# A change to a kernel

A Trainium2 kernel in raw Bass. Each change is traced through the code before it is run; then its result is given, and at the end why.

## The inputs

From the reference program:

~~~python
kernel_name = 'mk_vit_tower_d1_tok_img1024_r4_8afc2c'
~~~

The reference program's inputs, by name, type and shape:

~~~text
x: float32 [64, 3, 96, 96]
L0_tok_ln1_w: float32 [768]
L0_tok_ln1_b: float32 [768]
L0_tok_lin_w: float32 [768, 256]
L0_tok_lin_b: float32 [256]
L0_tok_ln2_w: float32 [256]
L0_tok_ln2_b: float32 [256]
L0_tok_pos_embedding: float32 [1, 37, 256]
L0_tok_cls_token: float32 [1, 1, 256]
L0_attn_Wq: float32 [256, 256]
L0_attn_bq: float32 [256]
L0_attn_Wk: float32 [256, 256]
L0_attn_bk: float32 [256]
L0_attn_Wv: float32 [256, 256]
L0_attn_bv: float32 [256]
L0_attn_Wo: float32 [256, 256]
L0_attn_bo: float32 [256]
L0_ffn_Wg: float32 [256, 1024]
L0_ffn_bg: float32 [1024]
L0_ffn_Wu: float32 [256, 1024]
L0_ffn_bu: float32 [1024]
L0_ffn_Wd: float32 [1024, 256]
L0_ffn_bd: float32 [256]
L0_ffn_Wq: float32 [256, 512]
L0_ffn_keys: float32 [4, 64, 2, 64]
L0_ffn_down_embed: float32 [1024, 256]
L0_ffn_up_embed: float32 [1024, 256]
~~~

## The kernel

This version passes the check below. Parts that the changes do not touch are left out, as marked.

~~~python
from contextlib import ExitStack
# ... lines 2 to 7 stand in the diff
AX = mybir.AxisListType.X
B, CH, IMG, P = 64, 3, 96, 16
NP_ = (IMG // P) ** 2
S = NP_ + 1
PD = P * P * CH
D = 256
H, DK = 16, 16
G = 3
R = G * S
C = R + 1
NA = -(-B // G)
KP = PD // 128
KD = D // 128
HC = H // KD
HB = H // 4
N = B * S
NB = -(-N // 128)
F = 1024
KF = F // 128
PH, NK, RET = 4, 64, 64
NE = 1024
XR = NE // NK
# ... lines 30 to 32 left out
def late(t, n):
    return not isinstance(t, int) or t >= n
# ... lines 35 to 40 left out
        body(t // 2, t % 2, lambda k, t=t: 0 <= t + k < n)
    with engine.Fori(lo // 2, hi // 2) as j:
        for u in (0, 1):
            body(j, u, lambda k: True)
    for t in range(hi, n + behind):
        body(t // 2, t % 2, lambda k, t=t: 0 <= t + k < n)
def tile_at(j, u, k):
    q = u + k
    return 2 * j + q, j + q // 2, q % 2
def vit_tower(nc, I, out, h1_dram):
    with ExitStack() as ctx:
        def sb(name, shape, dt=F32):
            return ctx.enter_context(nc.sbuf_tensor(name, shape, dt))
        def sem(name):
            return ctx.enter_context(nc.semaphore(name))
        ident = sb("ident", [128, 128])
# ... lines 57 to 63 stand in the diff
        lin_bias = sb("lin_bias", [C, D])
        ln2_w = sb("ln2_w", [C, D])
        pos = sb("pos", [C, D])
        pos_add = sb("pos_add", [C, D])
        wq = sb("wq", [128, KD, D])
        wk = sb("wk", [128, KD, D])
        wv = sb("wv", [128, KD, D])
        wo = sb("wo", [128, KD, D])
        bq = sb("bq", [128, KD])
        bk = sb("bk", [128, KD])
        bv = sb("bv", [C, D])
        bo = sb("bo", [C, D])
        mask_f = sb("mask_f", [4, 2 * C + 2 * HB * C])
        mask_b = sb("mask_b", [4, 2 * C + 2 * HB * C], BF16)
        sum_lhs = sb("sum_lhs", [C + 4, C], BF16)
        eps = sb("eps", [128, 1])
        mhalf = sb("mhalf", [128, 1])
        wg = sb("wg", [128, KD, F])
        wu = sb("wu", [128, KD, F])
        wd = sb("wd", [128, KF, D])
        bg = sb("bg", [128, KF])
        bu = sb("bu", [128, KF])
        bd = sb("bd", [128, D])
# ... lines 87 to 92 stand in the diff
        w_lin = sem("w_lin")
        w_a = sem("w_a")
        w_b = sem("w_b")
        w_b2 = sem("w_b2")
        const_f = sem("const_f")
        const_c = sem("const_c")
        mask_ready = sem("mask_ready")
        mask_moved = sem("mask_moved")
        rep_ready = sem("rep_ready")
# ... lines 102 to 107 stand in the diff
        phase_a_ready = sem("phase_a_ready")
        h1_stored = [sem("h1_stored0"), sem("h1_stored1")]
        h_loaded = [sem("h_loaded0"), sem("h_loaded1")]
        simw_ps = sem("simw_ps")
        simw_ready = sem("simw_ready")
        with ExitStack() as ca:
            def sa(name, shape, dt=F32):
# ... lines 115 to 120 stand in the diff
            st2 = sa("st2", [C, 2, 6])
            st3 = sa("st3", [C, 2, 6])
            mv1 = sa("mv1", [C, 2, 2])
            mv2 = sa("mv2", [C, 2, 2])
# ... lines 125 to 131 stand in the diff
            h = sa("h", [C, 2, D])
            hb = sa("hb", [C, 2, D])
            hn = sa("hn", [C, D])
            hnT = sa("hnT", [128, KD, C])
            qT = sa("qT", [128, KD, C])
            kT = sa("kT", [128, KD, C])
            qTb = sa("qTb", [128, KD, C], BF16)
            kTb = sa("kTb", [128, KD, C], BF16)
            headmask_b = sa("headmask_b", [128, HC, C], BF16)
            q_exp = sa("q_exp", [128, KD, HC, C])
            k_exp = sa("k_exp", [128, KD, HC, C], BF16)
            v_aug = sa("v_aug", [C, 2, H, DK + 1])
            mx = sa("mx", [C, H])
            diag = sa("diag", [C + 4, H, C], BF16)
            pT = sa("pT", [C, H, C])
            rden = sa("rden", [C, H])
            o = sa("o", [C, D])
            oT = sa("oT", [128, KD, C])
            h1 = sa("h1", [C, 2, D])
            ps_x = pa("ps_x", [128, 512])
            ps_y = pa("ps_y", [128, 512])
            ps_l = pa("ps_l", [128, 512])
            ps_o = pa("ps_o", [128, 512])
            ps_s = pa("ps_s", [128, 4, 512])
            x_loaded = [ctx.enter_context(nc.semaphore(f"x_loaded{u}")) for u in (0, 1)]
            st1_ready = sem("st1_ready")
            mv1_ready = sem("mv1_ready")
            st2_ready = sem("st2_ready")
            mv2_ready = sem("mv2_ready")
            st3_ready = sem("st3_ready")
            mv3_ready = sem("mv3_ready")
            ve_ready = [ctx.enter_context(nc.semaphore(f"ve_ready{k}")) for k in range(3)]
            rstd1_ready = sem("rstd1_ready")
            rstd2_ready = sem("rstd2_ready")
# ... lines 166 to 171 stand in the diff
            yn_ready = sem("yn_ready")
            yw_ready = sem("yw_ready")
            h_ready = sem("h_ready")
            hb_ready = sem("hb_ready")
            hn_ready = sem("hn_ready")
            hnT_ps = sem("hnT_ps")
            hnT_ready = sem("hnT_ready")
            k_ps = sem("k_ps")
            q_ps = sem("q_ps")
            kb_ready = sem("kb_ready")
            v_ps = sem("v_ps")
            qk_ready = sem("qk_ready")
            qb_ready = sem("qb_ready")
            kexp_ready = sem("kexp_ready")
            qexp_ready = sem("qexp_ready")
            v_ready = sem("v_ready")
# ... lines 188 to 228 left out
            def _(sp):
                def load_x(t, j, u):
                    if late(t, 2):
# ... lines 232 to 241 left out
                def body(j, u, has):
                    if has(4) and late(tile_at(j, u, 4)[0], 4):
# ... lines 244 to 274 left out
            def _(pool):
# ... lines 276 to 286 left out
                def body(j, u, has):
# ... lines 288 to 291 left out
                    if has(0):
                        t = tile_at(j, u, 0)[0]
                        for half in (0, 1):
                            heads = slice(half * H // 2, (half + 1) * H // 2)
# ... lines 296 to 308 left out
                    if has(1):
                        t, _, u1 = tile_at(j, u, 1)
                        if not late(t, 1):
                            pool.wait_ge(w_a, n_loads_a)
                        pool.wait_ge(h_ready, t + 1)
                        if late(t, 2):
                            pool.wait_ge(h1_ready, t - 1)
                        pool.tensor_tensor(hb[:, u1, :], h[:, u1, :], bo[:, :], ALU.add).then_inc(hb_ready, 1)
                steps(pool, body, NA, 3, 1)
            @block.vector
            def _(dve):
                dve.memset(v_aug[:, :, :, :], 1.0).then_inc(heads_ready, 1)
                def masks():
                    dve.wait_ge(w_lin, n_loads_lin)
                    dve.tensor_copy(ln1_b_rep[:, :, :],
                                    ln1_b[:, :].unsqueeze(2).to_broadcast([128, KP, C])).then_inc(rep_ready, 1)
                    dve.tensor_copy(mask_b[:, :], mask_f[:, :]).then_inc(mask_ready, 1)
                def fold_gain():
# ... lines 327 to 332 stand in the diff
                    dve.wait_ge(bias_ready, 1)
                def positions():
                    dve.wait_ge(w_b, n_loads_rows)
                    dve.tensor_tensor(pos_add[:, :], pos_add[:, :], pos[:, :], ALU.add).then_inc(pos_ready, 1)
                    dve.wait_ge(pos_ready, 1)
                def head_masks():
                    dve.wait_ge(w_a, n_loads_a)
                    dve.tensor_copy(headmask_b[:, :, :],
                                    headmask[:, :].unsqueeze(2).to_broadcast([128, HC, C])).then_inc(heads_ready, 1)
                    dve.wait_ge(heads_ready, 2)
                def aggregate(ready, mv, st, done, t, u):
                    if isinstance(t, int):
                        dve.wait_ge(ready, t + 1)
                    dve.bn_aggr(mv[:, u, :], st[:, u, :]).then_inc(done, 1)
                def normaliser(t, j, u):
                    if not isinstance(t, int):
# ... lines 349 to 364 left out
                def residual(t, j, u):
                    dve.wait_ge(wo_ps, t + 1)
                    dve.wait_ge(hb_ready, t + 1)
                    if late(t, 2):
# ... lines 369 to 374 left out
                    dve.bn_stats(st1[:, u, 0:6], xin[:, u, 0:PD // 2])
                    dve.bn_stats(st1[:, u, 6:12], xin[:, u, PD // 2:PD]).then_inc(st1_ready, 1)
                def norm1(t, j, u):
                    if not late(t, 1):
                        masks()
                    dve.wait_ge(rstd1_ready, t + 1)
                    if late(t, 2):
                        dve.wait_ge(xT_ps, t - 1)
                    dve.tensor_scalar(xn[:, u, :], xin[:, u, :], mv1[:, u, 0:1], rstd[:, 0, u:u + 1],
                                      ALU.subtract, ALU.mult).then_inc(xn_ready, 1)
                    if not late(t, 1):
                        fold_gain()
                def embed(t, j, u):
                    if not late(t, 1):
                        fold_bias()
                    dve.wait_ge(lin_ps, t + 1)
# ... lines 391 to 396 stand in the diff
                                      ALU.subtract, ALU.mult).then_inc(yn_ready, 1)
                def weigh(t, j, u):
                    if not late(t, 1):
                        positions()
                    if not isinstance(t, int):
                        dve.wait_ge(st1_ready, t + 3)
                    dve.wait_ge(yn_ready, t + 1)
                    dve.tensor_tensor(yw[:, :], yn[:, :], ln2_w[:, :], ALU.mult).then_inc(yw_ready, 1)
                def tokens(t, j, u):
                    dve.wait_ge(yw_ready, t + 1)
                    dve.tensor_tensor(h[:, u, :], yw[:, :], pos_add[:, :], ALU.add).then_inc(h_ready, 1)
                    dve.wait_ge(h_ready, t + 1)
                    dve.bn_stats(st3[:, u, :], h[:, u, :]).then_inc(st3_ready, 1)
                def norm3(t, j, u):
                    dve.wait_ge(rstd3_ready, t + 1)
                    dve.tensor_scalar(hn[:, :], h[:, u, :], mv3[:, u, 0:1], rstd[:, 2, u:u + 1],
                                      ALU.subtract, ALU.mult).then_inc(hn_ready, 1)
                def copy_hnT(t, j, u):
                    dve.wait_ge(hnT_ps, t + 1)
                    dve.tensor_copy(hnT[:, :, :],
                                    ps_y[:, 0:KD * C].rearrange("p (k c) -> p k c", k=KD)).then_inc(hnT_ready, 1)
                def expand(t, j, u):
                    if not late(t, 1):
# ... lines 420 to 432 left out
                                              headmask[:, :].unsqueeze(2).to_broadcast([128, HC, C]), ALU.mult)
                    i.then_inc(qexp_ready, 1)
                def body(j, u, has):
                    t1, u1 = tile_at(j, u, 1)[::2]
                    t3, u3 = tile_at(j, u, 3)[::2]
                    if has(1):
                        embed(*tile_at(j, u, 1))
                    if has(-1):
                        normaliser(*tile_at(j, u, -1))
                    if has(1):
                        aggregate(st2_ready, mv2, st2, mv2_ready, t1, u1)
                    if has(-1):
                        normalise(*tile_at(j, u, -1))
                    if has(0):
                        row_max(*tile_at(j, u, 0))
                    if has(1):
# ... lines 449 to 454 stand in the diff
                        aggregate(st1_ready, mv1, st1, mv1_ready, t3, u3)
                    if has(1):
                        tokens(*tile_at(j, u, 1))
                    if has(-1):
                        residual(*tile_at(j, u, -1))
                    if has(0) and not has(1):
# ... lines 461 to 466 stand in the diff
                        norm1(*tile_at(j, u, 3))
                    if has(1):
                        norm3(*tile_at(j, u, 1))
                        copy_hnT(*tile_at(j, u, 1))
                        expand(*tile_at(j, u, 1))
                steps(dve, body, NA, 3, 1)
            @block.scalar
            def _(act):
                def copy_xT(t, j, u):
# ... lines 476 to 484 stand in the diff
                                   ACT.Copy).then_inc(oT_ready, 1)
                def exp_scores(t, j, u):
                    for b in range(4):
                        act.wait_ge(st_ps, 4 * t + b + 1)
                        i = act.activation(pT[:, b * HB:(b + 1) * HB, :],
                                           ps_s[0:C, b, 0:HB * C].rearrange("p (h q) -> p h q", h=HB),
                                           ACT.Exp, scale=float(DK) ** -0.5)
                    i.then_inc(p_ready, 1)
                def copy_qk(t, j, u):
                    if not late(t, 1):
                        act.wait_ge(w_a, n_loads_a)
                    act.wait_ge(k_ps, t + 1)
                    if late(t, 1):
                        act.wait_ge(qexp_ready, t)
                    for c in range(KD):
                        i = act.activation(kTb[:, c, :], ps_x[:, c * C:(c + 1) * C], ACT.Identity,
                                           bias=bk[:, c:c + 1])
                    i.then_inc(kb_ready, 1)
                    for c in range(KD):
                        act.activation(kT[:, c, :], ps_x[:, c * C:(c + 1) * C], ACT.Identity,
                                       bias=bk[:, c:c + 1])
                    act.wait_ge(q_ps, t + 1)
                    for c in range(KD):
                        i = act.activation(qT[:, c, :], ps_y[:, c * C:(c + 1) * C], ACT.Identity,
                                           bias=bq[:, c:c + 1])
                    i.then_inc(qk_ready, 1)
                    act.wait_ge(qk_ready, t + 1)
                    act.activation(qTb[:, :, :], qT[:, :, :], ACT.Copy).then_inc(qb_ready, 1)
                def body(j, u, has):
                    if has(-1):
                        copy_oT(*tile_at(j, u, -1))
                    if has(2):
                        copy_xT(*tile_at(j, u, 2))
                    if has(0):
                        exp_scores(*tile_at(j, u, 0))
                    if has(1):
                        copy_qk(*tile_at(j, u, 1))
                for dst, src in loads_lin:
# ... lines 523 to 529 stand in the diff
                pe.wait_ge(rep_ready, 1)
                for k in range(KP):
                    i = pe.matmul(ps_o[0:C, 0:D], ln1_b_rep[:, k, :], lin_w[:, k, :], start=k == 0, stop=k == KP - 1)
                i.then_inc(bias_ps, 1)
                def transpose_x(t, j, u):
                    pe.wait_ge(xn_ready, t + 1)
                    if late(t, 2):
                        pe.wait_ge(qk_ready, t - 1)
                    for k in range(KP):
                        dst = ps_x[:, k * C:(k + 1) * C] if k < 4 else ps_y[:, (k - 4) * C:(k - 3) * C]
                        i = pe.transpose(dst, xn[:, u, k * 128:(k + 1) * 128], ident[0:C, 0:C])
                    i.then_inc(xT_ps, 1)
                def transpose_o(t, j, u):
                    pe.wait_ge(o_ready, t + 1)
                    for k in range(KD):
                        i = pe.transpose(ps_o[:, k * C:(k + 1) * C], o[:, k * 128:(k + 1) * 128], ident[0:C, 0:C])
                    i.then_inc(oT_ps, 1)
                def scores_for_max(t, j, u):
                    if not late(t, 1):
# ... lines 549 to 551 left out
                    if late(t, 1):
# ... lines 553 to 571 left out
                def transpose_hn(t, j, u, has_next):
                    if has_next:
                        pe.wait_ge(xT_ready, t + 2)
                    pe.wait_ge(hn_ready, t + 1)
                    for k in range(KD):
                        i = pe.transpose(ps_y[:, k * C:(k + 1) * C], hn[:, k * 128:(k + 1) * 128], ident[0:C, 0:C])
# ... lines 578 to 584 left out
                def project_v(t, j, u):
                    pe.wait_ge(hnT_ready, t + 1)
                    if not late(t, 1):
                        pe.wait_ge(w_a, n_loads_a)
                        pe.wait_ge(bias_ready, 1)
                    if late(t, 2):
# ... lines 591 to 594 left out
                def project(w, ps, m, done):
                    for k in range(KD):
                        i = pe.matmul(ps[:, m * C:(m + 1) * C], w[:, k, m * 128:(m + 1) * 128], hnT[:, k, :],
                                      start=k == 0, stop=k == KD - 1)
                    if m == KD - 1:
                        i.then_inc(done, 1)
                def fold_similarities():
                    pe.wait_ge(w_b2, 16 * len(loads_b))
                    for k, ps in ((0, ps_x), (1, ps_y)):
                        for n in range(2 * PH):
                            i = pe.matmul(ps[:, n * NK:(n + 1) * NK], wqf[:, n, k * 128:(k + 1) * 128],
                                          keys[:, n, :], start=True, stop=True)
                    i.then_inc(simw_ps, 1)
                def linear(t, k):
                    if k == 0:
                        pe.wait_ge(xT_ready, t + 1)
# ... lines 611 to 618 stand in the diff
                    if n == 0:
                        pe.wait_ge(p_ready, t + 1)
                        if has_next:
                            pe.wait_ge(v_ready, t + 2)
                        else:
                            pe.wait_ge(v_ready, t + 1)
                            pe.wait_ge(h1_ready, t)
                    i = pe.matmul(ps_o[0:C, n * (DK + 1):(n + 1) * (DK + 1)], pT[:, n, :],
                                  v_aug[:, u, n, :], start=True, stop=True)
                    if n == H - 1:
                        i.then_inc(pv_ps, 1)
                def body(j, u, has):
                    if has(0):
                        scores_for_max(*tile_at(j, u, 0))
                    if has(-1):
                        transpose_o(*tile_at(j, u, -1))
# ... lines 635 to 649 left out
                    if has(1):
                        project_v(*tile_at(j, u, 1))
                        for m in range(KD):
                            project(wk, ps_x, m, k_ps)
                    for k in range(2, KP):
                        if has(1) and k < 2 + KD:
                            project(wq, ps_y, k - 2, q_ps)
                        if has(2):
                            linear(t2, k)
                        if has(0):
                            for n in range((k - 2) * H // (KP - 2), (k - 1) * H // (KP - 2)):
                                weighted_values(t0, u, n, has(1))
                steps(pe, body, NA, 3, 1)
        with ExitStack() as cb:
            def sbb(name, shape, dt=F32):
                return cb.enter_context(nc.sbuf_tensor(name, shape, dt))
            def pb(name, shape):
                return cb.enter_context(nc.psum_tensor(name, shape, F32))
            hxb = sbb("hxb", [128, 2, D])
            stf = sbb("stf", [128, 2, 6])
            mvf = sbb("mvf", [128, 2, 2])
            vef = sbb("vef", [128, 1])
# ... lines 672 to 677 stand in the diff
            upp = sbb("upp", [128, 2, KF, 128])
            act_a = sbb("act_a", [128, KF, 128])
            hid = sbb("hid", [128, KF, 128])
            de_t = sbb("de_t", [128, NE // 128, 128])
            silu2 = sbb("silu2", [128, NE // 128, 128])
            top = sbb("top", [128, 2, PH, T8])
            grid = sbb("grid", [128, PH, T8, T8])
            best = sbb("best", [128, PH, T8])
            rel = sbb("rel", [128, PH, T8])
            erel = sbb("erel", [128, PH, T8])
            neg_m = sbb("neg_m", [128, PH])
            zsum = sbb("zsum", [128, PH])
            rz = sbb("rz", [128, PH])
            pair = sbb("pair", [128, PH, XR, NK])
            epair = sbb("epair", [128, PH, XR, NK])
            picked = sbb("picked", [128, PH])
            picked_sum = sbb("picked_sum", [128, 1])
            heads_one = sbb("heads_one", [128, 1])
            coef = sbb("coef", [128, 2, NE])
            wT = sbb("wT", [128, NE // 128, 128])
            res = sbb("res", [128, 2, D])
            ps_m = pb("ps_m", [128, 512])
            ps_out = pb("ps_out", [128, 512])
# ... lines 701 to 707 stand in the diff
                     "coef_ready half_ready sum_ready coefT_ps wT_ready out_ps res_ready "
                     "const_ready stored0 stored1").split()
            q = {n: cb.enter_context(nc.semaphore("b_" + n)) for n in names}
            stored = [q["stored0"], q["stored1"]]
            block = cb.enter_context(nc.Block())
            def rows_at(t):
                return N - 128 if isinstance(t, int) and t == NB - 1 else t * 128
            @block.sync
            def _(sp):
                def load_h(t, j, u):
                    if late(t, 2):
                        sp.wait_ge(q["hf_ready"], t - 1)
                        sp.wait_ge(q["hxb_ready"], t - 1)
                    sp.dma_start(hx[:, u, :], h1_dram[bass.ds(rows_at(t), 128), :]).then_inc(h_loaded[u], 16)
                def store(t, j, u):
                    sp.wait_ge(q["res_ready"], t + 1)
# ... lines 724 to 726 left out
                def body(j, u, has):
                    if has(3) and late(tile_at(j, u, 3)[0], 2):
# ... lines 729 to 735 left out
            def _(pool):
                pool.memset(heads_one[:, :], float(PH)).then_inc(q["const_ready"], 1)
                def body(j, u, has):
                    if has(1):
                        t, tj, tu = tile_at(j, u, 1)
                        pool.wait_ge(q["mvf_ready"], t + 1)
                        pool.tensor_tensor(vef[:, :], mvf[:, tu, 1:2], eps[:, :], ALU.add).then_inc(q["vef_ready"], 1)
                        pool.wait_ge(q["vef_ready"], t + 1)
                        pool.tensor_tensor(rstdf[:, tu:tu + 1], vef[:, :], mhalf[:, :],
                                           ALU.pow).then_inc(q["rstdf_ready"], 1)
                        if late(t, 2):
                            pool.wait_ge(q["res_ready"], t - 1)
                        pool.tensor_tensor(hxb[:, tu, :], hx[:, tu, :], bd[:, :], ALU.add).then_inc(q["hxb_ready"], 1)
                steps(pool, body, NB, 2, 1)
            @block.vector
            def _(dve):
                dve.wait_ge(q["const_ready"], 1)
                def stats(t, j, u):
                    dve.wait_ge(h_loaded[u], 16 * (j + 1))
                    if not isinstance(t, int):
                        dve.wait_ge(q["sims_ready"], t)
                    dve.bn_stats(stf[:, u, :], hx[:, u, :]).then_inc(q["stf_ready"], 1)
                def aggregate(t, j, u):
                    if isinstance(t, int):
                        dve.wait_ge(q["stf_ready"], t + 1)
                    dve.bn_aggr(mvf[:, u, :], stf[:, u, :]).then_inc(q["mvf_ready"], 1)
                def norm(t, j, u):
                    dve.wait_ge(q["rstdf_ready"], t + 1)
                    if late(t, 1):
# ... lines 765 to 770 stand in the diff
                    dve.wait_ge(q["e_tanh"], t + 1)
                    dve.scalar_tensor_tensor(silu2[:, :, :].rearrange("p a b -> p (a b)"),
                                             de_t[:, :, :].rearrange("p a b -> p (a b)"), 1.0,
                                             ps_e[:, :, :].rearrange("p a b -> p (a b)"),
                                             ALU.add, ALU.mult).then_inc(q["silu_ready"], 1)
                def top_keys(t, j, u):
                    if isinstance(t, int):
                        dve.wait_ge(q["sims_ready"], t + 1)
                    for p in range(2):
                        for n in range(PH):
                            i = dve.max(top[:, p, n, :], sims[:, u, p, n, :])
                    i.then_inc(q["top_ready"], 1)
                def top_pairs(t, j, u):
                    dve.wait_ge(q["top_ready"], t + 1)
                    dve.tensor_tensor(grid[:, :, :, :],
                                      top[:, 0, :, :].unsqueeze(3).to_broadcast([128, PH, T8, T8]),
                                      top[:, 1, :, :].unsqueeze(2).to_broadcast([128, PH, T8, T8]),
                                      ALU.add).then_inc(q["grid_ready"], 1)
                def best_pairs(t, j, u):
                    for n in range(PH):
                        i = dve.max(best[:, n, :], grid[:, n, :, :].rearrange("p a b -> p (a b)"))
                    i.then_inc(q["best_ready"], 1)
                def relative(t, j, u):
                    dve.wait_ge(q["best_ready"], t + 1)
                    dve.tensor_scalar(neg_m[:, :], best[:, :, 0], -1.0, None, ALU.mult).then_inc(q["negm_ready"], 1)
                    dve.tensor_tensor(rel[:, :, :], best[:, :, :],
                                      best[:, :, 0:1].to_broadcast([128, PH, T8]),
                                      ALU.subtract).then_inc(q["rel_ready"], 1)
# ... lines 799 to 803 left out
                def pair_sums(t, j, u, n):
                    if n == 0:
                        dve.wait_ge(q["grid_ready"], t + 1)
                    dve.tensor_tensor(pair[:, n, :, :],
                                      sims[:, u, 0, n, 0:XR].unsqueeze(2).to_broadcast([128, XR, NK]),
                                      sims[:, u, 1, n, :].unsqueeze(1).to_broadcast([128, XR, NK]),
                                      ALU.add).then_inc(q["pair_ready"], 1)
                def pick(t, j, u, n):
                    dve.wait_ge(q["epair_ready"], PH * t + n + 1)
# ... lines 813 to 816 left out
                def add_heads(t, j, u, n):
                    dve.wait_ge(q["picked_ready"], PH * t + n + 2)
# ... lines 819 to 821 left out
                def rest_of(t, j, u):
                    dve.wait_ge(q["picked_ready"], PH * t + PH)
                    dve.tensor_reduce(picked_sum[:, :], picked[:, :], AX, ALU.add).then_inc(q["sum_ready"], 1)
                def add_rest(t, j, u):
                    dve.wait_ge(q["half_ready"], t + 1)
                    dve.wait_ge(q["sum_ready"], t + 1)
                    dve.scalar_tensor_tensor(coef[:, 1, NE - 1:NE], coef[:, 1, NE - 1:NE], picked_sum[:, 0:1],
                                             heads_one[:, :], ALU.subtract, ALU.add).then_inc(q["coef_ready"], 1)
                def weights(t, j, u):
                    dve.wait_ge(q["coefT_ps"], t + 1)
                    dve.wait_ge(q["silu_ready"], t + 1)
                    if not isinstance(t, int):
                        dve.wait_ge(q["stf_ready"], t + 3)
                    if late(t, 1):
# ... lines 836 to 844 left out
                def mlp_b(t, j, u):
                    dve.wait_ge(q["act_ready"], t + 1)
                    dve.wait_ge(q["up_ready"], t + 1)
                    if late(t, 1):
# ... lines 849 to 851 left out
                def result(t, j, u):
                    dve.wait_ge(q["hxb_ready"], t + 1)
                    dve.wait_ge(q["out_ps"], t + 1)
                    if late(t, 2):
                        dve.wait_ge(stored[u], 16 * j)
                    dve.tensor_tensor(res[:, u, :], ps_out[:, 0:D], hxb[:, u, :], ALU.add).then_inc(q["res_ready"], 1)
                def body(j, u, has):
                    now, nxt, prv = tile_at(j, u, 0), tile_at(j, u, 1), tile_at(j, u, -1)
                    if has(1):
                        stats(*nxt)
                    if has(-1):
                        weights(*prv)
                    if has(1):
                        aggregate(*nxt)
                    if has(0):
                        top_keys(*now)
                    if has(1):
                        norm(*nxt)
                    if has(0):
                        top_pairs(*now)
                        pair_sums(*now, 0)
# ... lines 873 to 878 stand in the diff
                        pair_sums(*now, 3)
                    if has(-1):
                        result(*prv)
                    if has(0):
                        mlp_a(*now)
                        pick(*now, 0)
                        mlp_b(*now)
                        pick(*now, 1)
                        pick(*now, 2)
                        add_heads(*now, 0)
                        pick(*now, 3)
                        rest_of(*now)
                        add_heads(*now, 2)
                        add_rest(*now)
                steps(dve, body, NB, 2, 1)
            @block.scalar
            def _(act):
                def copy_hfT(t, j, u):
# ... lines 897 to 902 stand in the diff
                                   ACT.Copy).then_inc(q["sims_ready"], 1)
                def gates(t, j, u):
                    act.wait_ge(q["gate_ps"], t + 1)
                    for m in range(KF):
                        i = act.activation(gate[:, u, m, :], ps_g[:, m // 4, (m % 4) * 128:(m % 4 + 1) * 128],
                                           ACT.Identity, bias=bg[:, m:m + 1])
                    i.then_inc(q["gate_ready"], 1)
                    act.wait_ge(q["gate_ready"], t + 1)
                    act.activation(gate_t[:, u, :, :], gate[:, u, :, :], ACT.Tanh, scale=0.5).then_inc(q["gate_t_ready"], 1)
                def ups(t, j, u):
                    act.wait_ge(q["up_ps"], t + 1)
                    for m in range(KF):
                        i = act.activation(upp[:, u, m, :], ps_u[:, m // 4, (m % 4) * 128:(m % 4 + 1) * 128],
                                           ACT.Identity, bias=bu[:, m:m + 1])
                    i.then_inc(q["up_ready"], 1)
                def expert_tanh(t, j, u):
                    act.wait_ge(q["e_ps"], t + 1)
                    if late(t, 1):
                        act.wait_ge(q["silu_ready"], t)
                    act.activation(de_t[:, :, :].rearrange("p a b -> p (a b)"),
                                   ps_e[:, :, :].rearrange("p a b -> p (a b)"), ACT.Tanh, scale=0.5).then_inc(q["e_tanh"], 1)
                def exp_best(t, j, u):
                    act.wait_ge(q["rel_ready"], t + 1)
                    act.activation(erel[:, :, :], rel[:, :, :], ACT.Exp).then_inc(q["erel_ready"], 1)
                def shares(t, j, u, n):
                    act.wait_ge(q["negm_ready"], t + 1)
                    act.wait_ge(q["pair_ready"], PH * t + n + 1)
                    act.activation(epair[:, n, :, :], pair[:, n, :, :], ACT.Exp,
                                   bias=neg_m[:, n:n + 1]).then_inc(q["exp_ready"], 1)
                    act.wait_ge(q["exp_ready"], PH * t + n + 1)
                    act.wait_ge(q["rz_ready"], t + 1)
                    act.activation(epair[:, n, :, :], epair[:, n, :, :], ACT.Copy,
# ... lines 935 to 944 stand in the diff
                        copy_sims(*nxt)
                    if has(0):
                        shares(*now, 2)
                    if has(1):
                        expert_tanh(*nxt)
                    if has(0):
                        shares(*now, 3)
                    if has(1):
                        gates(*nxt)
                        ups(*nxt)
                steps(act, body, NB, 2, 1)
            @block.tensor
            def _(pe):
                def transpose_h(t, j, u):
                    pe.wait_ge(q["hf_ready"], t + 1)
                    if late(t, 1):
                        pe.wait_ge(q["sims_ready"], t)
                    for k in range(KD):
                        i = pe.transpose(ps_m[:, k * 128:(k + 1) * 128], hf[:, k * 128:(k + 1) * 128], ident[:, :])
# ... lines 964 to 971 stand in the diff
                        pe.wait_ge(q["silu_ready"], t)
                    by_feature(ps_e, down, q["e_ps"])
                def by_feature(ps, w, done):
                    for m in range(KF):
                        for k in range(KD):
                            i = pe.matmul(ps[:, m // 4, (m % 4) * 128:(m % 4 + 1) * 128],
                                          w[:, k, m * 128:(m + 1) * 128], hfT[:, k, :],
                                          start=k == 0, stop=k == KD - 1)
                    i.then_inc(done, 1)
                def gate_up(t, j, u):
                    if late(t, 2):
                        pe.wait_ge(q["wT_ready"], t - 1)
                    by_feature(ps_g, wg, q["gate_ps"])
                    if late(t, 1):
                        pe.wait_ge(q["up_ready"], t)
                    by_feature(ps_u, wu, q["up_ps"])
                def mlp_out(t, j, u):
                    pe.wait_ge(q["hid_ready"], t + 1)
                    if late(t, 1):
# ... lines 991 to 1009 left out
                def body(j, u, has):
                    now, nxt, prv = tile_at(j, u, 0), tile_at(j, u, 1), tile_at(j, u, -1)
                    if has(-1):
                        mlp_out(*prv)
                    if has(1):
                        transpose_h(*nxt)
                    if has(-1):
                        experts_out(*prv)
                    if has(1):
                        similarities(*nxt)
                        experts(*nxt)
                        gate_up(*nxt)
                    if has(0):
                        transpose_coef(*now, has(1))
                steps(pe, body, NB, 2, 1)
_WEIGHTS = None
def kernel(**inputs):
# ... lines 1027 to 1051 left out
    feeds = {
# ... lines 1053 to 1067 left out
        "wqf": np.ascontiguousarray(a["ffn_Wq"].reshape(D, 2 * PH, RET).transpose(2, 1, 0)),
        "keys": np.ascontiguousarray(a["ffn_keys"].transpose(3, 2, 0, 1).reshape(RET, 2 * PH, NK)),
# ... lines 1070 to 1079 left out
~~~

## The check

Each version is built for the chip and then run in the instruction-level simulator with its race detector on. The run must end, and the outputs must be finite and agree with the reference within bounds. A version can fail by a data race, a semaphore race, a deadlock, NaN or inf, wrong values, a read of memory that it has not written, or a refusal by the build. The simulator fills memory that was never written with NaN and refuses most reads of bytes that still belong to an earlier tile.

## Change 1, to the kernel above

~~~diff
--- before.py
+++ after.py
@@ -2,6 +2,7 @@
 import concourse.bass as bass
 from concourse import mybir
 F32 = mybir.dt.float32
+F32R = mybir.dt.float32r
 BF16 = mybir.dt.bfloat16
 ALU = mybir.AluOpType
 ACT = mybir.ActivationFunctionType
@@ -57,7 +58,6 @@
         nident = sb("nident", [C, C])
         headmask = sb("headmask", [128, HC])
         lin_w = sb("lin_w", [128, KP, D])
-        lin_f = sb("lin_f", [128, KP, D])
         ln1_w = sb("ln1_w", [128, KP])
         ln1_b = sb("ln1_b", [128, KP])
         ln1_b_rep = sb("ln1_b_rep", [128, KP, C])
@@ -87,6 +87,8 @@
         wqf = sb("wqf", [RET, 2 * PH, D])
         keys = sb("keys", [RET, 2 * PH, NK])
         simw = sb("simw", [128, KD, 2 * PH * NK])
+        simw_hi = sb("simw_hi", [128, KD, 2 * PH * NK], F32R)
+        simw_lo = sb("simw_lo", [128, KD, 2 * PH * NK], F32R)
         down = sb("down", [128, KD, NE])
         up = sb("up", [128, NE // 128, D])
         hx = sb("hx", [128, 2, D])
@@ -102,6 +104,9 @@
         bias_ready = sem("bias_ready")
         heads_ready = sem("heads_ready")
         fold_ready = sem("fold_ready")
+        lin_hi_ready = sem("lin_hi_ready")
+        lin_lo_ready = sem("lin_lo_ready")
+        simw_hi_ready = sem("simw_hi_ready")
         bias_ps = sem("bias_ps")
         pos_ready = sem("pos_ready")
         pos_zero = sem("pos_zero")
@@ -115,6 +120,9 @@
                 return ca.enter_context(nc.sbuf_tensor(name, shape, dt))
             def pa(name, shape):
                 return ca.enter_context(nc.psum_tensor(name, shape, F32))
+            lin_f = sa("lin_f", [128, KP, D])
+            lin_hi = sa("lin_hi", [128, KP, D], F32R)
+            lin_lo = sa("lin_lo", [128, KP, D], F32R)
             xin = sa("xin", [C, 2, PD])
             xn = sa("xn", [C, 2, PD])
             st1 = sa("st1", [C, 2, 12])
@@ -125,7 +133,8 @@
             mv3 = sa("mv3", [C, 2, 2])
             ve = sa("ve", [C, 3, 1])
             rstd = sa("rstd", [C, 3, 2])
-            xT = sa("xT", [128, KP, C])
+            xT_hi = sa("xT_hi", [128, KP, C], F32R)
+            xT_lo = sa("xT_lo", [128, KP, C], F32R)
             y = sa("y", [C, D])
             yn = sa("yn", [C, D])
             yw = sa("yw", [C, D])
@@ -166,6 +175,7 @@
             rstd3_ready = sem("rstd3_ready")
             xn_ready = sem("xn_ready")
             xT_ps = sem("xT_ps")
+            xT_hi_ready = sem("xT_hi_ready")
             xT_ready = sem("xT_ready")
             lin_ps = sem("lin_ps")
             y_ready = sem("y_ready")
@@ -327,6 +337,9 @@
                     dve.tensor_tensor(lin_f[:, :, :], lin_w[:, :, :],
                                       ln1_w[:, :].unsqueeze(2).to_broadcast([128, KP, D]),
                                       ALU.mult).then_inc(fold_ready, 1)
+                    dve.wait_ge(lin_hi_ready, 1)
+                    dve.tensor_tensor(lin_lo[:, :, :], lin_f[:, :, :], lin_hi[:, :, :],
+                                      ALU.subtract).then_inc(lin_lo_ready, 1)
                 def fold_bias():
                     dve.wait_ge(bias_ps, 1)
                     dve.tensor_tensor(lin_bias[:, :], ps_o[0:C, 0:D], lin_bias[:, :], ALU.add).then_inc(bias_ready, 1)
@@ -391,6 +404,15 @@
                     dve.tensor_tensor(y[:, :], ps_l[0:C, 0:D], lin_bias[:, :], ALU.add).then_inc(y_ready, 1)
                     dve.wait_ge(y_ready, t + 1)
                     dve.bn_stats(st2[:, u, :], y[:, :]).then_inc(st2_ready, 1)
+                def split_xT(t, j, u):
+                    dve.wait_ge(xT_hi_ready, t + 1)
+                    if late(t, 1):
+                        dve.wait_ge(lin_ps, t)
+                    for ks, ps in ((slice(0, 4), ps_x), (slice(4, KP), ps_y)):
+                        n = ks.stop - ks.start
+                        i = dve.tensor_tensor(xT_lo[:, ks, :], ps[:, 0:n * C].rearrange("p (k c) -> p k c", k=n),
+                                              xT_hi[:, ks, :], ALU.subtract)
+                    i.then_inc(xT_ready, 1)
                 def layer_norm2(t, j, u):
                     dve.wait_ge(rstd2_ready, t + 1)
                     dve.tensor_scalar(yn[:, :], y[:, :], mv2[:, u, 0:1], rstd[:, 1, u:u + 1],
@@ -449,6 +471,8 @@
                         layer_norm2(*tile_at(j, u, 1))
                     if has(3):
                         stats1(*tile_at(j, u, 3))
+                    if has(2):
+                        split_xT(*tile_at(j, u, 2))
                     if has(1):
                         weigh(*tile_at(j, u, 1))
                     if has(3):
@@ -461,6 +485,8 @@
                         dve.wait_ge(simw_ps, 1)
                         dve.tensor_copy(simw[:, 0, :], ps_x[:, :])
                         dve.tensor_copy(simw[:, 1, :], ps_y[:, :]).then_inc(simw_ready, 1)
+                        dve.wait_ge(simw_hi_ready, 1)
+                        dve.tensor_tensor(simw_lo[:, :, :], simw[:, :, :], simw_hi[:, :, :], ALU.subtract)
                     if has(1):
                         aggregate(st3_ready, mv3, st3, mv3_ready, t1, u1)
                     if has(3):
@@ -476,9 +502,9 @@
                     act.wait_ge(xT_ps, t + 1)
                     if late(t, 1):
                         act.wait_ge(lin_ps, t)
-                    act.activation(xT[:, 0:4, :], ps_x[:, 0:4 * C].rearrange("p (k c) -> p k c", k=4), ACT.Copy)
-                    act.activation(xT[:, 4:KP, :], ps_y[:, 0:2 * C].rearrange("p (k c) -> p k c", k=2),
-                                   ACT.Copy).then_inc(xT_ready, 1)
+                    act.activation(xT_hi[:, 0:4, :], ps_x[:, 0:4 * C].rearrange("p (k c) -> p k c", k=4), ACT.Copy)
+                    act.activation(xT_hi[:, 4:KP, :], ps_y[:, 0:2 * C].rearrange("p (k c) -> p k c", k=2),
+                                   ACT.Copy).then_inc(xT_hi_ready, 1)
                 def copy_oT(t, j, u):
                     act.wait_ge(oT_ps, t + 1)
                     act.activation(oT[:, :, :], ps_o[:, 0:KD * C].rearrange("p (k c) -> p k c", k=KD),
@@ -523,7 +549,11 @@
                     act.dma_start(dst, src).then_inc(w_lin, 16)
                 for dst, src in loads_a:
                     act.dma_start(dst, src).then_inc(w_a, 16)
+                act.wait_ge(fold_ready, 1)
+                act.activation(lin_hi[:, :, :], lin_f[:, :, :], ACT.Copy).then_inc(lin_hi_ready, 1)
                 steps(act, body, NA, 3, 1)
+                act.wait_ge(simw_ready, 1)
+                act.activation(simw_hi[:, :, :], simw[:, :, :], ACT.Copy).then_inc(simw_hi_ready, 1)
             @block.tensor
             def _(pe):
                 pe.wait_ge(w_lin, n_loads_lin)
@@ -611,8 +641,10 @@
                         if late(t, 1):
                             pe.wait_ge(y_ready, t)
                         else:
-                            pe.wait_ge(fold_ready, 1)
-                    i = pe.matmul(ps_l[0:C, 0:D], xT[:, k, :], lin_f[:, k, :], start=k == 0, stop=k == KP - 1)
+                            pe.wait_ge(lin_lo_ready, 1)
+                    pe.matmul(ps_l[0:C, 0:D], xT_hi[:, k, :], lin_lo[:, k, :], start=k == 0, stop=False)
+                    pe.matmul(ps_l[0:C, 0:D], xT_hi[:, k, :], lin_hi[:, k, :], start=False, stop=False)
+                    i = pe.matmul(ps_l[0:C, 0:D], xT_lo[:, k, :], lin_hi[:, k, :], start=False, stop=k == KP - 1)
                     if k == KP - 1:
                         i.then_inc(lin_ps, 1)
                 def weighted_values(t, u, n, has_next):
@@ -672,6 +704,8 @@
             rstdf = sbb("rstdf", [128, 2])
             hf = sbb("hf", [128, D])
             hfT = sbb("hfT", [128, KD, 128])
+            hfT_hi = sbb("hfT_hi", [128, KD, 128], F32R)
+            hfT_lo = sbb("hfT_lo", [128, KD, 128], F32R)
             sims = sbb("sims", [128, 2, 2, PH, NK])
             gate = sbb("gate", [128, 2, KF, 128])
             gate_t = sbb("gate_t", [128, 2, KF, 128])
@@ -701,7 +735,7 @@
             ps_e = pb("ps_e", [128, 2, 512])
             ps_g = pb("ps_g", [128, 2, 512])
             ps_u = pb("ps_u", [128, 2, 512])
-            names = ("stf_ready mvf_ready vef_ready rstdf_ready hf_ready hxb_ready hfT_ps hfT_ready "
+            names = ("stf_ready mvf_ready vef_ready rstdf_ready hf_ready hxb_ready hfT_ps hfT_ready hi_ready lo_ready "
                      "sim_ps sims_ready e_ps e_tanh gate_ps up_ps gate_ready gate_t_ready up_ready "
                      "silu_ready top_ready grid_ready best_ready rel_ready negm_ready erel_ready z_ready "
                      "rz_ready pair_ready exp_ready epair_ready picked_ready act_ready hid_ready "
@@ -765,6 +799,12 @@
                         dve.wait_ge(q["hfT_ps"], t)
                     dve.tensor_scalar(hf[:, :], hx[:, u, :], mvf[:, u, 0:1], rstdf[:, u:u + 1],
                                       ALU.subtract, ALU.mult).then_inc(q["hf_ready"], 1)
+                def split_hfT(t, j, u):
+                    dve.wait_ge(q["hi_ready"], t + 1)
+                    if late(t, 1):
+                        dve.wait_ge(q["sim_ps"], t)
+                    dve.tensor_tensor(hfT_lo[:, :, :], hfT[:, :, :], hfT_hi[:, :, :],
+                                      ALU.subtract).then_inc(q["lo_ready"], 1)
                 def expert_silu(t, j, u):
                     if late(t, 1):
                         dve.wait_ge(q["wT_ready"], t)
@@ -873,6 +913,9 @@
                         best_pairs(*now)
                         relative(*now)
                         pair_sums(*now, 1)
+                    if has(1):
+                        split_hfT(*nxt)
+                    if has(0):
                         normaliser(*now)
                         expert_silu(*now)
                         pair_sums(*now, 2)
@@ -897,6 +940,8 @@
                     act.wait_ge(q["hfT_ps"], t + 1)
                     act.activation(hfT[:, :, :], ps_m[:, 0:D].rearrange("p (k c) -> p k c", k=KD),
                                    ACT.Copy).then_inc(q["hfT_ready"], 1)
+                    act.activation(hfT_hi[:, :, :], ps_m[:, 0:D].rearrange("p (k c) -> p k c", k=KD),
+                                   ACT.Copy).then_inc(q["hi_ready"], 1)
                 def copy_sims(t, j, u):
                     act.wait_ge(q["sim_ps"], t + 1)
                     act.activation(sims[:, u, :, :, :].rearrange("p a b c -> p (a b c)"), ps_m[:, :],
@@ -935,10 +980,11 @@
                                    scale=rz[:, n:n + 1]).then_inc(q["epair_ready"], 1)
                 def body(j, u, has):
                     now, nxt = tile_at(j, u, 0), tile_at(j, u, 1)
+                    if has(0):
+                        exp_best(*now)
                     if has(1):
                         copy_hfT(*nxt)
                     if has(0):
-                        exp_best(*now)
                         shares(*now, 0)
                         shares(*now, 1)
                     if has(1):
@@ -964,8 +1010,11 @@
                     i.then_inc(q["hfT_ps"], 1)
                 def similarities(t, j, u):
                     pe.wait_ge(q["hfT_ready"], t + 1)
+                    pe.wait_ge(q["lo_ready"], t + 1)
                     for k in range(KD):
-                        i = pe.matmul(ps_m[:, :], hfT[:, k, :], simw[:, k, :], start=k == 0, stop=k == KD - 1)
+                        pe.matmul(ps_m[:, :], hfT_hi[:, k, :], simw_lo[:, k, :], start=k == 0, stop=False)
+                        pe.matmul(ps_m[:, :], hfT_hi[:, k, :], simw_hi[:, k, :], start=False, stop=False)
+                        i = pe.matmul(ps_m[:, :], hfT_lo[:, k, :], simw_hi[:, k, :], start=False, stop=k == KD - 1)
                     i.then_inc(q["sim_ps"], 1)
                 def experts(t, j, u):
                     if late(t, 1):
~~~

### Trace

1. The diff, in its order.
 - New dtype name `F32R`.
 - `lin_f` leaves the persistent set and becomes `sa("lin_f", ...)` in the first phase. `lin_hi` and `lin_lo` [128, 6, 256] join it.
 - `simw_hi` and `simw_lo` [128, 2, 512] are persistent.
 - New semaphores: `lin_hi_ready`, `lin_lo_ready`, `simw_hi_ready`, `xT_hi_ready`, and in the second phase `hi_ready` and `lo_ready`.
 - `xT` becomes `xT_hi` and `xT_lo`.
 - `fold_gain` waits for the scalar queue, then writes `lin_lo`.
 - `split_xT` on the vector queue reads `ps_x`, `ps_y` and `xT_hi`, and now raises `xT_ready`.
 - The vector body gains the `split_xT` call, and a wait on `simw_hi_ready` followed by `simw_lo`.
 - `copy_xT` writes `xT_hi`. The scalar queue makes `lin_hi` before `steps` and `simw_hi` after it.
 - `linear` becomes three matmuls per k.
 - Second phase: `hfT_hi`, `hfT_lo`, `split_hfT`, `exp_best` moved ahead of `copy_hfT`, and three matmuls per k in `similarities`.

2. Constants: S = 37, R = 111, C = 112, KP = 6, KD = 2, NA = 22, NB = 19. Does the space hold? The persistent set after the change is close to 97.8 KB: the big weights take about 8 KB each, and the two new `simw` parts take 4,096 B each. The first phase adds about 78 KB, of which 18,432 B is the `lin_` trio and 5,376 B the `xT` pair. The second phase adds about 100 KB, mainly `pair` and `epair` at 16,384 B each and `gate`, `gate_t`, `upp` and `coef` at 8,192 B each. The larger total is near 198 KB, against about 208 KiB (212,992 B) usable. No overflow.

3. Operand legality. `lin_lo` subtracts two SBUF tensors, both starting at partition 0. `split_xT` has one PSUM input and one SBUF input, and the Trainium skill's PSUM page permits at most one tensor input from PSUM for VectorE. Each matmul pairs an `F32R` stationary with an `F32R` moving operand, with 256 or 512 output columns, so one bank suffices. A small doubt over the builder stays for this dtype.

4. Accumulation in `ps_l`: at k = 0 the first matmul has `start=True`, the other seventeen do not, and only the `xT_lo` one at k = 5 stops. Matmuls interleaved with the chain write other tensors. The group sums hi·lo + hi·hi + lo·hi, which is the intended product. The same shape holds in `similarities`. Closed.

5. Does the start deadlock? At t = -3 the vector queue runs `norm1(0)`, then `fold_gain`: the multiply raises `fold_ready` to 1, then `dve.wait_ge(lin_hi_ready, 1)`. The scalar queue has issued its DMAs and stands at `act.wait_ge(fold_ready, 1)`; it then writes `lin_hi` and raises the semaphore. Neither needs its own loop first. The tensor queue's `pe.wait_ge(lin_lo_ready, 1)` orders `lin_lo`, and `lin_hi` through it. Closed.

6. A middle trip, t = 5: `split_xT(7)` waits `xT_hi_ready >= 8`. The scalar queue's `copy_xT(7)` waits `xT_ps >= 8`, whose `transpose_x(7)` needs `xn_ready >= 8`, raised by `norm1(7)` in trip 4. Could `ps_x` be overwritten while `split_xT` reads it? `transpose_hn(6)` does `pe.wait_ge(xT_ready, t + 2)`, that is 8, now raised after the second subtraction, and the later `ps_x` writes of `project` follow it. Rewriting `xT_hi` and `xT_lo` waits on `lin_ps`, after their last reads. The position of `transpose_x` in the tensor body is among lines left out, so its order cannot be shown fully; nothing printed forms a cycle here.

7. The last trips, and the new wait around `simw_hi`. `steps(..., NA, 3, 1)` ends with `for t in range(hi, n + behind)`, so t runs to 22 on both queues. The vector condition `if has(0) and not has(1)` holds only at t = 21, since 21 < 22 and 22 is not. There it copies `simw`, raises `simw_ready` to 1, then executes `dve.wait_ge(simw_hi_ready, 1)`.
 Who raises it? Only `act.activation(simw_hi[:, :, :], ...)`, which stands after `steps(act, body, NA, 3, 1)`. Can the scalar queue finish `steps` while the vector queue waits inside trip 21?

8. Scalar trip t = 22: `has(-1)` is 0 <= 21 < 22, true, so `copy_oT(21)` runs `act.wait_ge(oT_ps, t + 1)`, that is 22. `oT_ps` is raised once per `transpose_o`; the 22nd is `transpose_o(21)`, in the tensor queue's trip 22, behind `pe.wait_ge(o_ready, t + 1)`, again 22.
 The output `o` of tile 21 comes from `normalise(*tile_at(j, u, -1))`, which the vector queue calls under `has(-1)`. For tile 21 that is trip 22, after trip 21's wait. The body of `normalise` is left out, but its calls are printed, the vector body divides the tile into `normaliser` and `normalise` there, and tile 21 is reached with offset -1 only at t = 22.

9. Could tile 21's `o` exist before the vector queue reaches trip 22? `o` needs the weighted sums of tile 21, and `weighted_values(21)` is itself in tensor trip 21 under `has(0)`. The vector trip 21 handles tile 20 in its `normaliser` and `normalise` calls. So `o_ready` stays at 21 and the suspicion does not close.
 The cycle is: vector trip 21 waits `simw_hi_ready`; scalar waits `oT_ps >= 22` before making it; tensor waits `o_ready >= 22`; vector must pass trip 21 to raise that. It holds on any schedule, because all three streams are in program order.

10. Second phase, briefly. `similarities` waits both `hfT_ready` and `lo_ready`; `lo_ready` follows `hi_ready`, so overwriting `ps_m` comes after both scalar reads. `exp_best` now precedes `copy_hfT`, and its `rel_ready` comes from `relative`, ahead of `split_hfT` on the vector queue, so that order is consistent. `hfT_lo` is rewritten only after `sim_ps >= t`. No fault visible.

11. Weighing. Space, accumulation, the starting handshake and the `ps_x` handover hold as far as printed. The certain fault is the `simw_hi_ready` wait inside vector trip 21, whose producer sits behind scalar trip 22. It stops the first phase near its end, before any output can be compared. The only rival is a refusal over the `F32R` operands, for which nothing printed speaks. The forecast is a deadlock.

Verdict before the run: it deadlocks (chance of passing: 4 in 100).

### Result

The version deadlocked.

~~~text
DeadlockException: Deadlock detected!
simulate(): machine quiescent with 22 timeline(s) still parked — deadlock:
  Core 0: DVE waits for ACT, ACT waits for PE, PE waits for DVE.
  The program has branches, so an instruction said to be still to come may never run.
  Core 0: DVE is stuck at I-1020 (TensorTensor, kernel.py:489): simw_hi_ready (Sem114) is 0 and must be >= 1. ACT I-1333 (
~~~

## Trying a fix

Steps 7 to 9 found it. I-1020, the `simw_lo` subtraction, needs `simw_hi_ready` at 1 but sees 0: the message's DVE, ACT, PE ring is step 9's cycle. The ACT part is cut. The subtraction must follow the vector queue's `steps`, so trip 22 can run first.

~~~diff
--- before.py
+++ after.py
@@ -486,6 +486,4 @@
                         dve.tensor_copy(simw[:, 0, :], ps_x[:, :])
                         dve.tensor_copy(simw[:, 1, :], ps_y[:, :]).then_inc(simw_ready, 1)
-                        dve.wait_ge(simw_hi_ready, 1)
-                        dve.tensor_tensor(simw_lo[:, :, :], simw[:, :, :], simw_hi[:, :, :], ALU.subtract)
                     if has(1):
                         aggregate(st3_ready, mv3, st3, mv3_ready, t1, u1)
@@ -497,4 +495,8 @@
                         expand(*tile_at(j, u, 1))
                 steps(dve, body, NA, 3, 1)
+                dve.wait_ge(simw_hi_ready, 1)
+                dve.tensor_tensor(simw_lo[:, :, :], simw[:, :, :], simw_hi[:, :, :],
+                                  ALU.subtract).then_inc(simw_ready, 1)
+                dve.wait_ge(simw_ready, 2)
             @block.scalar
             def _(act):
~~~

Vector trip 22 can now raise `o_ready` to 22, which frees `transpose_o(21)`, `copy_oT(21)` and then `simw_hi`. The second `simw_ready` increment follows the scalar wait for 1, so it should not race, and the wait for 2 completes `simw_lo` before the phase ends. No space is added. The remaining risk is a fault in the second phase or in the values, which the deadlock hid; the printed handshakes there look consistent. Chance of passing: 84 in 100.

The patched version passed the check.

The run confirms that the simulated kernel ends with agreeing outputs and that the deadlock hid no second fault that this check finds; it was not run on a chip. Moving the wait and subtraction cures the fault and keeps the split. The try said that the subtraction must follow `steps`, which is stricter than needed: it has to follow only the work that the scalar queue's last trip needs, so a place in vector trip 22 after `normalise` would also break the cycle, if `normalise` raises `o_ready` as taken. The need for the added second `simw_ready` increment and the wait for 2 is not proven.

## Why change 1 failed

The deciding rule comes from the code: a wait must not precede, on its queue, work that its producer needs. Before the change, the vector queue waited in this place only for `simw_ps`, which the tensor queue raises without needing a later vector trip; the call of `fold_similarities` is left out, but the version before the change passed. The Trainium skill (architecture overview) says that each engine has its own stream and that engines synchronise only through semaphores, so a chip would hang too.

The trace in hindsight. Steps 7 to 9 decided it, and they hold: `range(hi, n + behind)` with 22 and 1 ends at trip 22, the condition holds only at 21, and the scalar and tensor waits both need 22.

Steps 8 and 9 rested on the left-out body of `normalise`, taken to raise `o_ready`; step 6 rested on the unseen call of `transpose_x`. The pass of the patched version settles, for this check, the doubt of step 3 over the `F32R` operands and the open order of step 6, and it agrees with step 2 that the space holds, since the patch leaves those lines alone.

To carry over. When a wait is added on one queue for work of another queue, trace all that stands before that work on the other queue, its remaining loop trips included, and check that none of it needs, directly or through a third queue, work that stands after the wait on the waiting queue.
